# A change to a kernel

A Trainium2 kernel in raw Bass. Each change is traced through the code before it is run; then its result is given, and at the end why.

## The inputs

From the reference program:

~~~python
kernel_name = 'mk_perceiver_d1_seqx_r4_199f71'
~~~

The reference program's inputs, by name, type and shape:

~~~text
x: float32 [32, 64, 512]
ctx_2048: float32 [32, 256, 512]
mask_BxS2_bk0: bool [32, 256]
L0_attn_wq_a_w: float32 [384, 512]
L0_attn_wq_a_b: float32 [384]
L0_attn_q_norm_w: float32 [384]
L0_attn_wq_b_w: float32 [3072, 384]
L0_attn_wq_b_b: float32 [3072]
L0_attn_wkv_a_w: float32 [192, 512]
L0_attn_wkv_a_b: float32 [192]
L0_attn_kv_norm_w: float32 [128]
L0_attn_wkv_b_w: float32 [4096, 128]
L0_attn_wo_w: float32 [512, 2048]
L0_attn_wo_b: float32 [512]
L0_ffn_gate_w: float32 [512, 8]
L0_ffn_up_w: float32 [512, 2048]
L0_ffn_down_w: float32 [2048, 512]
L0_ffn_expert_weight: float32 [512, 512]
L0_ffn_ln_gamma: float32 [512]
L0_ffn_ln_beta: float32 [512]
~~~

## The kernel

This version passes the check below. Parts that the changes do not touch are left out, as marked.

~~~python
from contextlib import ExitStack
import concourse.bass as bass
from concourse import mybir
F32 = mybir.dt.float32
F32R = mybir.dt.float32r
BF16 = mybir.dt.bfloat16
U8 = mybir.dt.uint8
U16 = mybir.dt.uint16
ALU = mybir.AluOpType
ACT = mybir.ActivationFunctionType
AX_X = mybir.AxisListType.X
P = 128
BATCH, SEQ, HID, CTX = 32, 64, 512, 256
TOK = BATCH * SEQ
PAIRS = TOK // P
KH = HID // P
HEADS, QLR, KVLR, NOPE, ROPE, VD = 16, 384, 128, 128, 64, 128
KQ = QLR // P
QKD = NOPE + ROPE
ZW = QLR + KVLR + ROPE
QUADS, BLK = 4, 32
ZBLK = KQ + 2
ZB = QUADS * ZBLK * BLK
HP = HEADS // 2
VECTORS = HEADS + KQ
INTER, NEXP = 2048, 8
# ... lines 27 to 46 left out
class Area:
    def __init__(self, nc, stage, at, end):
        self.nc, self.stage, self.at, self.end = nc, stage, at, end
    def __call__(self, name, shape, dt=F32):
        t = self.nc.alloc_sbuf_tensor_at(self.stage + "_" + name, shape, dt, offset=self.at)
        self.at += room(shape, dt)
        assert self.at <= self.end, (name, self.at, self.end)
        return t
    def pair(self, name, shape):
        return self(name + "_hi", shape, F32R), self(name + "_lo", shape, F32R)
WQ_COLS = HEADS * QKD
RAW_A, RAW_B = 2 * HEADS * P + KQ * WQ_COLS + 6 * HID, 10 * HID
OVER_X = 10
class Memory:
    def __init__(self, nc):
        def at(name, shape, offset, dt=F32):
            return nc.alloc_sbuf_tensor_at("m_" + name, shape, dt, offset=offset)
        low = -(-nc.sbuf_base // 64) * 64
        base, top = low + 7168, 229344
        self.low = Area(nc, "m", low, base)
        end = top - 1792
        kept = Area(nc, "m", end, top)
        self.vec_rows, self.vec_cols = kept("vec_rows", [VECTORS + HP, P]), kept("vec_cols", [P, VECTORS])
        self.ident = kept("ident", [P, P])
        self.causal = kept("causal", [P, HEADS // 4 * 32])
        self.q_bias, self.rope_bias = kept("q_bias", [P, HEADS]), kept("rope_bias", [P, HP])
        self.neg_half, self.eps = kept("neg_half", [P, 4]), kept("eps", [P, 4])
        self.bias_cols = at("bias_cols", [P, HEADS, 35], low)
        self.bias_rows = at("bias_rows", [P, P], low + room([P, HEADS, 35]))
        tile = room([P, HID])
        half = room([P, HEADS * P])
        wq, wvo = room([P, KQ, WQ_COLS]), room([P, HEADS, HID])
        self.raw = at("raw", [P, RAW_A + RAW_B], base)
        self.keys_raw = self.raw[:, 0:HEADS * P].rearrange("p (h c) -> p h c", h=HEADS)
        self.values_raw = self.raw[:, HEADS * P:2 * HEADS * P].rearrange("p (h c) -> p h c", h=HEADS)
        self.wq_raw = self.raw[:, 2 * HEADS * P:2 * HEADS * P + KQ * WQ_COLS].rearrange("p (k n) -> p k n", k=KQ)
        self.out_raw = self.raw[:, 2 * HEADS * P + KQ * WQ_COLS:].rearrange("p (h n) -> p h n", h=HEADS)
        unit = [P, 6 * HEADS // 4 * 32]
        self.sc, self.pT_hi = at("sc", unit, base), at("pT_hi", unit, base, F32R)
        self.pT, self.pT_lo = at("pT", unit, base + room(unit)), at("pT_lo", unit, base + room(unit), F32R)
        self.by_sin1 = at("by_sin1", [P, 4 * P], base + 2 * room(unit))
        assert 2 * room(unit) + room([P, 4 * P]) <= half
        self.oT_hi = at("oT_hi", [P, HEADS // 4, 4 * P], base + half, F32R)
        self.wq_lo = at("wq_lo", [P, KQ, WQ_COLS], base + 2 * half, F32R)
        self.wvo_lo = at("wvo_lo", [P, HEADS, HID], base + 2 * half + wq, F32R)
        tail = base + 2 * half + wq + wvo
        self.x_tiles = tail - OVER_X * tile
        ctx = tail + (PAIRS - OVER_X) * tile
        self.loads = Area(nc, "m", tail, ctx)
        self.contexts = Area(nc, "x", ctx, ctx + 8 * KH * tile)
        self.rest = Area(nc, "x", ctx + 8 * KH * tile, end)
        self.wq_hi = at("wq_hi", [P, KQ, WQ_COLS], ctx, F32R)
        self.wvo_hi = at("wvo_hi", [P, HEADS, HID], ctx + wq, F32R)
        a = ctx + wq + wvo
        self.after = (a, end)
        def over(name, shape, offset, dt=F32):
            return nc.alloc_sbuf_tensor_at("f_" + name, shape, dt, offset=offset)
        def weight(name, shape, hi, lo):
            return (over(name + "_hi", shape, hi, F32R), over(name + "_raw", shape, lo), over(name + "_lo", shape, lo, F32R))
        self.up = weight("up", [P, KH, INTER], ctx, base + 2 * half)
        self.down = weight("down", [P, KI, HID], ctx + wq, base + 2 * half + wq)
        up = room([P, KH, INTER])
        quad, part, z_in = 4 * tile, KH // 2 * room([P, 4 * P]), room([P, 4, ZW + ROPE])
        self.x2 = over("x2", [P, 4, HID], tail)
        self.x_in = over("x_in", [P, 4 * QUADS, KH, BLK], a)
        self.xn = over("xn", [P, HID], tail + z_in)
        ex = room([P, KH, NEXP + HID])
        ex_at = a + quad
        self.ex = weight("ex", [P, KH, NEXP + HID], ex_at, ex_at + ex)
        self.h = over("h", [P, 2, 512], low)
        start, slots = ex_at + 2 * ex, 6 * tile
        self.hT = ([over(f"hT_hi{n}", [P, 4 * P], start + n * tile, F32R) for n in range(6)],
                   [over(f"hT_lo{n}", [P, 4 * P], base + n * tile, F32R) for n in range(6)])
        self.y = [over("y0", [P, HID], tail + quad), over("y1", [P, HID], base + slots),
                  over("y2", [P, HID], low + 2 * tile), over("y3", [P, HID], base + slots + tile)]
        self.gamma = over("gamma", [P, HID], start + slots)
        self.beta = over("beta", [P, HID], start + slots + tile)
        xnT_hi = over("xnT_hi", [P, KH, 4 * P], start + slots + 2 * tile, F32R)
        assert start + slots + 2 * tile + quad <= end
        self.row = over("row", [P, HID], start + slots + 2 * tile + quad)
# ... lines 127 to 135 stand in the diff
        self.top, self.scale = free("top", [P, 4, 8]), free("scale", [P, 4])
class Banks:
    def __init__(self, nc, ctx):
        (self.turn0, self.free, self.score, self.prob, self.turn1, self.read, self.z0, self.z1) = (
            ctx.enter_context(nc.psum_tensor("b_" + n, [P, 512], F32))
            for n in "turn0 free score prob turn1 read z0 z1".split())
        self.ring = [self.turn0, self.free, self.score, self.prob]
def stage_x(nc, ctx, A, scratch, mem, banks, w):
    sb, pair = mem.rest, mem.rest.pair
    x_all = nc.alloc_sbuf_tensor_at("x_x_all", [P, PAIRS, HID], F32, offset=mem.x_tiles)
    RING = 4
    ctxT = mem.contexts("ctxT", [P, RING, KH, 2 * CTX])
    ctx_in = mem.contexts("ctx_in", [P, RING, KH, HID])
    ident = mem.ident
    w_hi = sb("w_hi", [P, KH, ZW], F32R)
    w_raw = nc.alloc_sbuf_tensor_at("x_w_raw", [P, KH, ZW], F32, offset=sb.at)
    w_lo = sb("w_lo", [P, KH, ZW], F32R)
    zbuf = sb("zbuf", [P, 2, ZB])
    zblk = zbuf[:, :, 0:ZB - KVLR].rearrange("p a (r k j) -> p a r k j", r=QUADS, k=ZBLK - 1)
    zb = sb("zb", [P, 2, ZW])
    junk = sb("junk", [P, QLR])
    rope_tmp = sb("rope_tmp", [P, 2, ROPE])
    small = sb("small", [P, 2 * ROPE + ZW + KVLR])
    cos, sin = small[:, 0:ROPE], small[:, ROPE:2 * ROPE]
    qkv_b, kv_w = small[:, 2 * ROPE:2 * ROPE + ZW], small[:, 2 * ROPE + ZW:]
    neg_half = mem.neg_half
    stats = [sb("stats0", [P, 6]), sb("stats1", [P, 6])]
    mean_var = [sb("mean_var0", [P, 2]), sb("mean_var1", [P, 2])]
    var_eps = [sb("var_eps0", [P, 1]), sb("var_eps1", [P, 1])]
    rstd = [sb("rstd0", [P, 1]), sb("rstd1", [P, 1])]
    shift = [sb("shift0", [P, 1]), sb("shift1", [P, 1])]
    negmax = sb("negmax", [P, 1])
    esum = sb("esum", [P, 1])
    rinv = sb("rinv", [P, 1])
    rvalid = sb("rvalid", [P, 1])
    ssq = sb("ssq", [P, 2])
    q_var = sb("q_var", [P, 2])
    q_rstd = sb("q_rstd", [P, 2])
    xnT1 = [pair("xnT1a", [P, KH, P]), pair("xnT1b", [P, KH, P])]
    xn1 = sb("xn1", [P, HID])
    probs = sb("probs", [P, CTX])
    pT = sb("pT", [P, CTX // P, P])
    xnT0 = sb("xnT0", [P, KH, P])
    xn0 = sb("xn0", [P, HID])
    picks = sb("picks", [P, PAIRS + CTX // P, P], U16)
    mask_u8 = sb("mask_u8", [BATCH, CTX], U8)
    b_turn0, b_turn1, b_score, b_prob, b_read = banks.turn0, banks.turn1, banks.score, banks.prob, banks.read
    b_z = [banks.z0, banks.z1]
    s = {n: ctx.enter_context(nc.semaphore("x_" + n)) for n in (
        "x_loaded0 x_loaded1 x_loaded2 x_loaded3 x_loaded4 x_loaded5 masks_loaded small_loaded w_loaded ctxT_first0 ctxT_first1 "
        "ctxT_loaded0 ctxT_loaded1 ctxT_loaded2 ctxT_loaded3 ctx_loaded0 ctx_loaded1 ctx_loaded2 ctx_loaded3 x1_first x1_rest "
        "z_stored0 z_stored1 pool_setup consts masks_built w_hi w_lo "
        "stats0 var0 eps0 rstd0 shift0 norm0 turned0 xT0 stats1 var1 eps1 rstd1 shift1 norm1 turned1 xT1_hi xT1_lo "
        "scored maxed exped inverted validated p_turned pT "
        "read x1_done z_made z_biased squared q_var q_rstd q_scaled z_parts z_kv z_rope").split()}
    x_t = A["x"].rearrange("(t b) s d -> t (b s) d", b=2)
    x1_t = scratch["x1"].rearrange("(t p) d -> t p d", p=P)
    z_t = scratch["z"].rearrange("(t p) d -> t p d", p=P)
    mask_rows = picks[:, PAIRS:].bitcast(BF16).rearrange("p a n -> p (a n)")
    XR = 6
    QUERIES_AT = (11, 12, 12, 13, 13, 13)
    ZH = ZW // 2
    def has(p):
        return 0 <= p < PAIRS
    def slots(slot):
        for p in range(PAIRS):
            slot(p, p % 2)
    def write_z(eng, p, par):
        eng.wait_ge(s["z_kv"], p + 1)
        eng.wait_ge(s["z_rope"], p + 1)
        eng.wait_ge(s["q_scaled"], p + 1)
        eng.dma_start(z_t[p], zbuf[:, par]).then_inc(s[f"z_stored{par}"], 16)
    def sync(sp):
        def load_x(p):
            if p >= XR:
                sp.wait_ge(s[f"x_loaded{p % XR}"], 16 * (p // XR))
            sp.dma_start(x_all[:, p], x_t[p]).then_inc(s[f"x_loaded{p % XR}"], 16)
        def load_ctxT(p):
            if p >= RING:
                sp.wait_ge(s["scored"], p - RING + 1)
# ... lines 216 to 270 left out
    def gpsimd(pool):
# ... lines 272 to 294 left out
        def rotate(p, par):
# ... lines 296 to 304 left out
            twice = [rope_tmp[:, n, :].rearrange("p (q j) -> p q j", j=BLK).unsqueeze(1).broadcast_to([P, 2, 2, BLK]) for n in range(2)]
# ... lines 306 to 323 left out
    def scalar(act):
        a = nc.scalar
        flat = "p k n -> p (k n)"
        def norm(k, p, dst, src):
            act.wait_ge(s[f"shift{k}"], p + 1)
            act.wait_ge(s[f"turned{k}"], p)
            a.activation(dst[:], src, ACT.Identity, scale=rstd[k][:], bias=shift[k][:]).then_inc(s[f"norm{k}"], 1)
        def turned0(p):
            act.wait_ge(s["turned0"], p + 1)
            act.wait_ge(s["scored"], p)
            a.copy(xnT0[:].rearrange(flat), b_turn0[:]).then_inc(s["xT0"], 1)
        def turned1_hi(p, par):
# ... lines 336 to 338 left out
            a.copy(xnT1[par][0][:].rearrange(flat), b_turn1[:]).then_inc(s["xT1_hi"], 1)
# ... lines 340 to 344 left out
        def turned_probs(p):
            act.wait_ge(s["p_turned"], p + 1)
            act.wait_ge(s["read"], p)
            a.copy(pT[:].rearrange(flat), b_prob[:, 0:CTX]).then_inc(s["pT"], 1)
# ... lines 349 to 382 left out
    def vector(dve):
# ... lines 384 to 386 left out
        def split(lo, src, hi, done):
            v.tensor_tensor(lo, src, hi.bitcast(F32), ALU.subtract).then_inc(done, 1)
# ... lines 389 to 475 left out
    def tensor(pe):
        t = nc.tensor
        def turn(dst, src, n=KH):
# ... lines 479 to 489 left out
        def project(p, par):
# ... lines 491 to 494 left out
            for n in range(2):
                pe.wait_ge(s["z_biased"], 2 * p)
                cols = slice(ZH * n, ZH * n + ZH)
                for k in range(KH):
                    mm = mm3(nc, b_z[n][:, 0:ZH], (xnT1_hi[:, k], xnT1_lo[:, k]), (w_hi[:, k, cols], w_lo[:, k, cols]),
                             k == 0, k == KH - 1)
                mm.then_inc(s["z_made"], 1)
        def score(p):
# ... lines 503 to 509 left out
            for k in range(KH):
                if p == 0 and k % 2 == 0:
                    pe.wait_ge(s[f"ctxT_first{k // 2}"], 16)
                for b in range(2):
                    rows = slice(SEQ * b, SEQ * b + SEQ)
                    mm = t.matmul(b_score[rows, 0:CTX], xnT0[:, k, rows], ctxT[:, p % RING, k, CTX * b:CTX * b + CTX],
                                  start=False, stop=k == KH - 1)
# ... lines 517 to 550 left out
        return dict(read=read, project=project, turn1=turn1)
# ... lines 552 to 554 left out
    def over(eng):
        for par in range(2):
            eng.wait_ge(s[f"z_stored{par}"], 8 * PAIRS)
    return dict(sync=sync, gpsimd=gpsimd, scalar=scalar, vector=vector, tensor=tensor,
                tiles_stored=tiles_stored, over=over, s=s)
def stage_m(nc, ctx, A, scratch, mem, banks, w, x):
# ... lines 561 to 570 left out
    assert PARTS == QUADS and QB == BLK
    def sem_set(names):
        return {n: ctx.enter_context(nc.semaphore("m_" + n)) for n in names.split()}
# ... lines 574 to 576 left out
    z_in = load("z_in", [P, PARTS * T4, ZBLK, BLK])
# ... lines 578 to 594 left out
    def part(c):
# ... lines 596 to 598 left out
    z_loaded = ctx.enter_context(nc.semaphore("m_z_loaded"))
    kv_loaded = ctx.enter_context(nc.semaphore("m_kv_loaded"))
    KV_LOADS, Z_LOADS = 16 * PARTS, 32 * PARTS
    def load_z(sp, g):
        for r in range(QUADS):
            wide = (ZBLK - 1) * BLK
            sp.dma_start(z_in[part(r), :, 0:ZBLK - 1].rearrange("p n k j -> p n (k j)"),
                         z_rows[g][:, :, wide * r:wide * r + wide]).then_inc(z_loaded, 16)
            sp.dma_start(z_in[part(r), :, ZBLK - 1], z_rows[g][:, :, ZB - KVLR + BLK * r:ZB - KVLR + BLK * r + BLK]).then_inc(z_loaded, 16)
    def load_kv(sp, g):
        for c in range(PARTS):
            sp.dma_start(kv_raw[part(c)], z_values[g, c][:, :, ZB - KVLR:]).then_inc(kv_loaded, 16)
# ... lines 611 to 638 left out
    def sync(sp):
# ... lines 640 to 648 left out
        def store_x2(g):
            sp.wait_ge(s["x2_done"], T4 * UNITS * (g + 1))
            for c in range(PARTS):
                sp.dma_start(x2_t[g, c], x1[part(c)]).then_inc(s["x2_stored"], 16)
# ... lines 653 to 659 left out
        def load_x1(g):
            for c in range(PARTS):
                sp.dma_start(x1[part(c)], x1_t[g, c]).then_inc(s["x1_loaded"], 16)
# ... lines 663 to 682 left out
    def gpsimd(pool):
# ... lines 684 to 686 left out
        for c in range(PARTS):
            rows = causal[part(c)].rearrange("p (h k) -> p h k", k=QB)
# ... lines 689 to 699 left out
        def latent(g, k):
            pool.wait_ge(s["zq_hi"], KQ * g + k + 1)
            q.tensor_tensor(zT_lo[:, k], zT[:, k], zT_hi[:, k].bitcast(F32), ALU.subtract).then_inc(s["zq_lo"], 1)
# ... lines 703 to 725 left out
    def scalar(act):
        a = nc.scalar
        def latent(g, k):
# ... lines 729 to 731 left out
            a.copy(zT_hi[:, k], zT[:, k]).then_inc(s["zq_hi"], 1)
        def values(g):
            act.wait_ge(kv_loaded, KV_LOADS * (g + 1))
            act.wait_ge(s["pv"], UNITS * g)
            a.copy(kv_hi[:], kv_raw[:]).then_inc(s["kv_hi"], 1)
# ... lines 737 to 741 left out
        def probs(u):
            act.wait_ge(s["p_turned"], u + 1)
            act.wait_ge(s["pv"], u)
            a.copy(pT_hi[:], pT[:]).then_inc(s["pT_hi"], 1)
        def out(u):
            act.wait_ge(s["pv"], u + 1)
            act.wait_ge(s["projected"], T4 * u)
            for c in (2, 3, 0, 1):
                a.copy(of_part(oT_hi, c), b_o[c][:].rearrange("p (t h q) -> p t h q", t=T4, h=HU)).then_inc(s["oT_hi"], 1)
# ... lines 751 to 778 left out
    def vector(dve):
        v = nc.vector
        def split(lo, src, hi, done):
            v.tensor_tensor(lo, src, hi.bitcast(F32), ALU.subtract).then_inc(done, 1)
# ... lines 783 to 833 left out
        def shift(u):
# ... lines 835 to 838 left out
            v.tensor_tensor(rows, rows, mx[:].rearrange("p b w h -> p (b w h)").unsqueeze(2).broadcast_to([P, BLOCKS, QB]),
                            ALU.subtract).then_inc(s["shifted"], 1)
# ... lines 841 to 907 left out
    def tensor(pe):
# ... lines 909 to 946 left out
        def weigh(g, u, last=False):
# ... lines 948 to 952 left out
            for b in range(2):
                for n, (kv, p) in enumerate(((kv_hi, pT_lo), (kv_lo, pT_hi), (kv_hi, pT_hi))):
                    for k in range(2):
                        cols = slice(2 * P * b + P * k, 2 * P * b + 2 * P)
                        of = slice(3 * P * b + 2 * P * k, 3 * P * b + 2 * P + P * k)
                        for c in range(PARTS):
                            mm = t_.matmul(b_o[c][:, cols], kv[part(c), 2 * b + k], p[part(c), of],
                                           start=n == 0 and k == 0, stop=n == 2 and k == 1)
            mm.then_inc(s["pv"], 1)
        def scores(g, u):
# ... lines 963 to 972 left out
            for b in range(2):
                for k in range(2):
                    for h in range(2):
                        for c in range(PARTS):
                            t_.matmul(b_s[h][part(c), cols(b, k)], keys_all[:, 0, 2 * b + k, c], queries(qT[:, h::2], b, k, c),
                                      start=b == 0 and k == 0, stop=False)
            for b in range(2):
                for k in range(2):
                    for h in range(2):
                        for c in range(PARTS):
                            of = slice(SEQ * h, SEQ * h + SEQ)
                            mm = t_.matmul(b_s[h][part(c), cols(b, k)], keys_all[of, 1, 2 * b + k, c], queries(qpe[of], b, k, c),
# ... lines 985 to 1021 left out
class Weights:
# ... lines 1023 to 1030 left out
    def __init__(self, nc, ctx, A, mem, banks):
# ... lines 1032 to 1034 left out
        self.s = {n: ctx.enter_context(nc.semaphore("w_" + n)) for n in
                  "vec_loaded keys_loaded raw_loaded last_loaded turned cols cleared filled hi lo biased q_bias rope".split()}
# ... lines 1037 to 1050 left out
    def load_raw(self, sp, first, n, done):
        sp.dma_start(self.mem.raw[:, first:first + n], self.A["attn_raw"][:, first:first + n]).then_inc(self.s[done], 16)
# ... lines 1053 to 1063 left out
    def turn_vectors(self, pe):
        pe.wait_ge(self.s["vec_loaded"], 16)
        self.nc.tensor.transpose(self.banks.free[:, 0:VECTORS + HP], self.vec_rows[:],
                                 self.mem.ident[0:VECTORS + HP, 0:VECTORS + HP]).then_inc(self.s["turned"], 1)
# ... lines 1068 to 1084 left out
    def columns(self, dve):
        dve.wait_ge(self.s["turned"], 1)
# ... lines 1087 to 1113 left out
    def scalar(self, act):
# ... lines 1115 to 1120 left out
        def values_hi(j):
            act.wait_ge(s["filled"], self.KEY_FILLS + j + 1)
            a.copy(mem.wvo_hi[:, j], self.bank(self.KEY_FILLS + j)[:]).then_inc(s["hi"], 1)
        return dict(keys_hi=keys_hi, values_hi=values_hi)
    def vector(self, dve):
        v, s, mem = self.nc.vector, self.s, self.mem
        def keys_lo(f):
            dve.wait_ge(s["hi"], f + 1)
            k, cols = f % KQ, self.key_cols(f)
            v.scalar_tensor_tensor(mem.wq_lo[:, k, cols], self.bank(f)[:], self.q_norm[:, k:k + 1], mem.wq_hi[:, k, cols].bitcast(F32),
                                   ALU.mult, ALU.subtract).then_inc(s["lo"], 1)
        def bias():
            dve.wait_ge(s["biased"], 2)
            turned = self.banks.free[:, P:2 * P].rearrange("p (c n) -> p c n", c=4)[:, :, 0:HEADS // 4]
            v.tensor_copy(mem.q_bias[:].rearrange("p (a c) -> p c a", c=4), turned).then_inc(s["q_bias"], 1)
        def values_lo(j):
            f = self.KEY_FILLS + j
            dve.wait_ge(s["hi"], f + 1)
            v.tensor_tensor(mem.wvo_lo[:, j], self.bank(f)[:], mem.wvo_hi[:, j].bitcast(F32), ALU.subtract).then_inc(s["lo"], 1)
        return dict(keys_lo=keys_lo, bias=bias, values_lo=values_lo)
    def gpsimd(self, pool):
        g, s, mem = self.nc.gpsimd, self.s, self.mem
        def rope_scaled(n):
            pool.wait_ge(s["raw_loaded"], 16 * self.RAW_LOADS)
            pool.wait_ge(s["cols"], 3)
            raw = mem.wq_raw[:, :, self.rope_cols(n)]
            g.tensor_tensor(raw, raw, self.q_norm.unsqueeze(2).broadcast_to([P, KQ, HEADS * ROPE // self.ROPE_ROUNDS]),
# ... lines 1148 to 1151 left out
        def rope_lo(n):
            pool.wait_ge(s["rope"], 3 + 2 * n)
            g.tensor_tensor(mem.wq_lo[:, :, self.rope_cols(n)], mem.wq_raw[:, :, self.rope_cols(n)],
                            mem.wq_hi[:, :, self.rope_cols(n)].bitcast(F32), ALU.subtract).then_inc(s["rope"], 1)
        return dict(rope_scaled=rope_scaled, rope_hi=rope_hi, rope_lo=rope_lo)
def stage_f(nc, ctx, A, scratch, out, mem, banks, m):
# ... lines 1158 to 1165 left out
    def sem_set(names):
        return {n: ctx.enter_context(nc.semaphore("f_" + n)) for n in names.split()}
    up_hi, up_raw, up_lo = mem.up
    down_hi, down_raw, down_lo = mem.down
    ex_hi, ex_raw, ex_lo = mem.ex
    x_in, row, xnT_raw = mem.x_in, mem.row, mem.xnT_raw
    x2, xn, h, y, gamma, beta = mem.x2, mem.xn, mem.h, mem.y, mem.gamma, mem.beta
    xnT_hi, xnT_lo = mem.xnT
# ... lines 1174 to 1182 left out
    xn_rows = scratch["x1"].rearrange("(g j c i) d -> g j i c d", j=T4, c=QUADS, i=BLK)
    def quad(r):
        return slice(BLK * r, BLK * r + BLK)
# ... lines 1186 to 1190 left out
    s = sem_set("x2_loaded row_loaded small out_stored xn_stored x_in_loaded stats0 var0 eps0 rstd0 norm0 "
                "stats1 var1 eps1 rstd1 scaled1 turned xT_hi xT_lo up relu squared h_hi h_lo "
# ... lines 1193 to 1208 left out
    for c in range(UP_CHUNKS):
        parts[f"up{c}"] = (cols_of(up_hi, c), cols_of(up_raw, c), cols_of(up_lo, c), [(cols_of(up_raw, c), up_t[c])])
# ... lines 1211 to 1215 left out
    w_loaded = [ctx.enter_context(nc.semaphore(f"f_w_loaded{n}")) for n in range(FLIGHT)]
    loaded_after = [16 * sum(len(chunks[d][3]) for d in range(c % FLIGHT, c + 1, FLIGHT)) for c in range(CHUNKS)]
    def sync(sp):
# ... lines 1219 to 1222 left out
        def block_row(g, j):
            if g > 1 and j == 0:
                sp.wait_ge(s["turned"], T4 * g)
            sp.dma_start(xn_t[g, j], xn[:]).then_inc(s["xn_stored"], 16)
            sp.wait_ge(s["xn_stored"], 16 * (rows_before(g, j) + 1))
            for r in range(QUADS):
                sp.dma_start(x_in[quad(r), QUADS * j:QUADS * j + QUADS].rearrange("p c k n -> p c (k n)"),
# ... lines 1230 to 1244 left out
        def groups():
            for g in range(GROUPS):
                if g:
                    sp.wait_ge(s["out_done"], T4 * g)
                    sp.dma_start(out_t[g - 1], x2[:]).then_inc(s["out_stored"], 16)
                    sp.wait_ge(s["out_stored"], 16 * g)
                    load_x2(g)
                if g < LAST:
                    load_row(g + 1, 0)
                    for j in range(T4):
                        sp.wait_ge(s["norm0"], T4 * (g + 1) + j + 1)
                        if j + 1 < T4:
                            load_row(g + 1, j + 1)
                        block_row(g + 1, j)
            for j in range(T4):
                sp.wait_ge(s["out_done"], T4 * LAST + j + 1)
                sp.dma_start(out_t[LAST][:, j], x2[:, j]).then_inc(s["out_stored"], 16)
            sp.wait_ge(s["out_stored"], 16 * (LAST + T4))
        return dict(load_x2=load_x2, load_weights=load_weights, load_small=load_small, second_x2=second_x2, groups=groups)
    def gpsimd(pool):
        q = nc.gpsimd
        def rsqrt(k, g):
            pool.wait_ge(s[f"var{k}"], T4 * (g + 1))
            q.tensor_tensor(ve[k][:], mv[k][:, :, 1], eps[:], ALU.add).then_inc(s[f"eps{k}"], 1)
            pool.wait_ge(s[f"eps{k}"], g + 1)
            q.tensor_tensor(rstd[k][:], ve[k][:], neg_half[:], ALU.pow).then_inc(s[f"rstd{k}"], 1)
        def rsqrt_row(g, j):
            pool.wait_ge(s["var0"], T4 * g + j + 1)
            q.tensor_tensor(ve[0][:, j:j + 1], mv[0][:, j, 1:2], eps[:, 0:1], ALU.add).then_inc(s["eps0"], 1)
            pool.wait_ge(s["eps0"], rows_before(g, j) + 2)
            q.tensor_tensor(rstd[0][:, j:j + 1], ve[0][:, j:j + 1], neg_half[:, 0:1], ALU.pow).then_inc(s["rstd0"], 1)
        def rsqrt_last(j):
            pool.wait_ge(s["var1"], T4 * LAST + j + 1)
            q.tensor_tensor(ve[1][:, j:j + 1], mv[1][:, j, 1:2], eps[:, 0:1], ALU.add).then_inc(s["eps1"], 1)
            pool.wait_ge(s["eps1"], LAST + j + 1)
            q.tensor_tensor(rstd[1][:, j:j + 1], ve[1][:, j:j + 1], neg_half[:, 0:1], ALU.pow).then_inc(s["rstd1"], 1)
        def low_part(g, c):
            k = KI * g + c
            if k == 0:
                pool.wait_ge(m["s"]["pv"], m["ALL"])
            if k == 4:
                pool.wait_ge(m["s"]["projected"], 4 * m["ALL"])
            pool.wait_ge(s["h_hi"], k + 1)
            q.tensor_tensor(hT_lo[k % 6][:], h[:, k % 2], hT_hi[k % 6][:].bitcast(F32), ALU.subtract).then_inc(s["h_lo"], 1)
        def add_beta(g, j):
            pool.wait_ge(s["small"], 32)
            if g:
                pool.wait_ge(s["x2_loaded"], 16 * (g + 1))
            else:
                pool.wait_ge(s["norm0"], T4)
            q.tensor_tensor(x2[:, j], x2[:, j], beta[:], ALU.add).then_inc(s["x2_beta"], 1)
        def group(g):
            for c in range(KI):
                low_part(g, c)
                first = 11 if g else 6
                if 10 <= c < 10 + T4 and g < LAST:
                    rsqrt_row(g + 1, c - 10)
                if first <= c < first + T4:
                    add_beta(g, c - first)
            if g < LAST:
                rsqrt(1, g)
            else:
                for j in range(T4):
                    rsqrt_last(j)
        def groups():
            for g in range(GROUPS):
                group(g)
        return dict(rsqrt=rsqrt, groups=groups)
    def scalar(act):
        a = nc.scalar
        def round_weights(c):
            hi, raw, _, _ = chunks[c]
            if ORDER[c] == "ex":
                act.wait_ge(m["s"]["projected"], 4 * m["ALL"])
            act.wait_ge(w_loaded[c % FLIGHT], loaded_after[c])
            a.copy(hi, raw).then_inc(s["w_hi"], 1)
        def turned(g, j):
            act.wait_ge(s["turned"], j + 1)
            a.copy(xnT_hi[:, :, P * j:P * j + P], first_t[j][:].rearrange("p (k n) -> p k n", k=KH)).then_inc(s["xT_hi"], 1)
        def turned_row(g, k):
# ... lines 1325 to 1331 stand in the diff
            if k >= 2:
                act.wait_ge(s["h_lo"], k - 1)
            a.activation(h[:, k % 2], bank_u(k)[:], ACT.Relu).then_inc(s["relu"], 1)
        def h_round(g, c):
            k = KI * g + c
            act.wait_ge(s["squared"], k + 1)
            if k >= 6:
                act.wait_ge(s["down"], steps_done(k - 6))
            a.copy(hT_hi[k % 6][:], h[:, k % 2]).then_inc(s["h_hi"], 1)
        def weigh(g, j):
            act.wait_ge(s["sum2"], T4 * g + j + 1)
            if g:
                act.wait_ge(s["out_done"], T4 * g)
            a.activation(y[j][:, 0:HALF], b_e[:, NEXP:NEXP + HALF], ACT.Copy, scale=scale[:, j:j + 1]).then_inc(s["weighted"], 1)
            a.activation(y[j][:, HALF:], b_g[:, 0:HALF], ACT.Copy, scale=scale[:, j:j + 1]).then_inc(s["weighted"], 1)
        def chunk(g, c):
            relu(g, c)
            h_round(g, c)
            if c in EXPERT:
                weigh(g, EXPERT[c])
        def tail(g):
            if g < LAST:
                for k in range(KH):
                    turned_row(g + 1, k)
        def groups():
            for g in range(1, GROUPS):
                for c in range(KI):
                    chunk(g, c)
                tail(g)
        return dict(round_weights=round_weights, turned=turned, relu=relu, h_round=h_round, chunk=chunk, tail=tail, groups=groups)
    def vector(dve):
        v = nc.vector
        def var(k, g, j, src):
            v.bn_stats(stats[k][:, j], src).then_inc(s[f"stats{k}"], 1)
            dve.wait_ge(s[f"stats{k}"], T4 * g + j + 1)
            v.bn_aggr(mv[k][:, j], stats[k][:, j]).then_inc(s[f"var{k}"], 1)
        def first_var(g, j):
            if g:
                dve.wait_ge(s["row_loaded"], 16 * (rows_before(g, j) + 1))
                var(0, g, j, row[:])
            else:
                dve.wait_ge(s["x2_loaded"], 16)
                var(0, g, j, x2[:, j])
        def norm0(g, j):
            dve.wait_ge(s["rstd0"], 1)
            if j:
                dve.wait_ge(s["turned"], j)
            v.tensor_scalar(xn[:], x2[:, j], mv[0][:, j, 0:1], rstd[0][:, j:j + 1],
                            ALU.subtract, ALU.mult).then_inc(s["norm0"], 1)
        def norm_row(g, j):
            dve.wait_ge(s["rstd0"], rows_before(g, j) + 2)
            dve.wait_ge(s["turned"], T4)
            if rows_before(g, j):
                dve.wait_ge(s["xn_stored"], 16 * rows_before(g, j))
            v.tensor_scalar(xn[:].rearrange("p (r k n) -> p r k n", r=QUADS, k=KH), row[:].rearrange("p (k r n) -> p r k n", k=KH, r=QUADS),
                            mv[0][:, j, 0:1], rstd[0][:, j:j + 1], ALU.subtract, ALU.mult).then_inc(s["norm0"], 1)
        def turn_row(g, k):
# ... lines 1389 to 1398 stand in the diff
            v.tensor_tensor(lo, raw, hi.bitcast(F32), ALU.subtract).then_inc(s["w_lo"], 1)
        def turned(g, j):
            dve.wait_ge(s["xT_hi"], T4 * g + j + 1)
            tok = slice(P * j, P * j + P)
            v.tensor_tensor(xnT_lo[:, :, :, tok], first_t[j][:].rearrange("p (a k n) -> p a k n", a=2, k=KH // 2),
                            xnT_hi[:, :, tok].bitcast(F32).rearrange("p (a k) n -> p a k n", a=2), ALU.subtract).then_inc(s["xT_lo"], 1)
        def square(g, c):
            k = KI * g + c
            dve.wait_ge(s["relu"], k + 1)
            v.tensor_tensor(h[:, k % 2], h[:, k % 2], h[:, k % 2], ALU.mult).then_inc(s["squared"], 1)
        def gate(g, j):
            dve.wait_ge(s["expert"], T4 * g + j + 1)
            v.max(top[:, j], b_e[:, 0:NEXP]).then_inc(s["top"], 1)
            dve.wait_ge(s["top"], T4 * g + j + 1)
            if g:
                dve.wait_ge(s["weighted"], 2 * T4 * g)
            v.tensor_tensor(scale[:, j:j + 1], top[:, j, 0:1], top[:, j, 1:2], ALU.add).then_inc(s["sum2"], 1)
        def add_down(g, j):
            dve.wait_ge(s["down"], STEPS * g + STEPS - T4 + j + 1)
            dve.wait_ge(s["weighted"], 2 * (T4 * g + j + 1))
            v.tensor_tensor(y[j][:], b_d[j][:], y[j][:], ALU.add).then_inc(s["summed"], 1)
            dve.wait_ge(s["summed"], T4 * g + j + 1)
            if g:
                dve.wait_ge(s["eps1"], g)
            var(1, g, j, y[j][:])
        def scale_gamma(g, j):
            dve.wait_ge(s["small"], 32)
            dve.wait_ge(s["var1"], T4 * g + j + 1)
            v.scalar_tensor_tensor(y[j][:], y[j][:], mv[1][:, j, 0:1], gamma[:], ALU.subtract, ALU.mult).then_inc(s["scaled1"], 1)
        def finish(g, j):
            dve.wait_ge(s["x2_beta"], T4 * (g + 1))
            dve.wait_ge(s["rstd1"], g + 1 if g < LAST else LAST + j + 1)
            dve.wait_ge(s["scaled1"], T4 * g + j + 1)
            v.scalar_tensor_tensor(x2[:, j], y[j][:], rstd[1][:, j:j + 1], x2[:, j],
                                   ALU.mult, ALU.add).then_inc(s["out_done"], 1)
        def chunk(g, c):
            square(g, c)
            if g and c < T4:
                scale_gamma(g - 1, c)
            if g and T4 <= c < 2 * T4:
                finish(g - 1, c - T4)
            if 11 <= c < 11 + T4 and g < LAST:
                norm_row(g + 1, c - 11)
            if 10 <= c < 10 + T4 and g < LAST:
                first_var(g + 1, c - 10)
            if c in EXPERT:
                gate(g, EXPERT[c])
        def tail(g):
            if g < LAST:
                for k in range(KH):
                    turn_row(g + 1, k)
            for j in range(T4):
                if g < LAST:
                    split_row(g + 1, j)
                add_down(g, j)
                if g == LAST:
                    scale_gamma(g, j)
                    if j:
                        finish(g, j - 1)
            if g == LAST:
                finish(g, T4 - 1)
        def groups():
            for g in range(1, GROUPS):
                for c in range(KI):
                    chunk(g, c)
                tail(g)
        return dict(first_var=first_var, norm0=norm0, split_weights=split_weights, turned=turned, square=square,
                    chunk=chunk, tail=tail, groups=groups)
    def tensor(pe):
        t = nc.tensor
        def turn(g, j):
            pe.wait_ge(s["norm0"], T4 * g + j + 1)
            if g and j < 2:
                pe.wait_ge(s["weighted"], 2 * T4 * g)
            elif j:
                pe.wait_ge(s["xT_lo"], T4 * g + j - 1 if g else 1)
            for k in range(KH):
                last = t.transpose(first_t[j][:, P * k:P * k + P], xn[:, P * k:P * k + P], ident[:])
            last.then_inc(s["turned"], 1)
        def up(g, c):
            k = KI * g + c
            if c == 0:
                pe.wait_ge(s["xT_lo"], T4 * (g + 1))
            if g == 0 and c % 2 == 0:
                pe.wait_ge(s["w_lo"], AT[f"up{c // 2}"] + 1)
# ... lines 1484 to 1486 left out
            for n in range(KH):
                mm = mm3(nc, bank_u(k)[:], (up_hi[:, n, cols], up_lo[:, n, cols]),
                         (xnT_hi[:, n], xnT_lo[:, n // 2, n % 2]), n == 0, n == KH - 1)
            mm.then_inc(s["up"], 1)
        def expert(g, j):
# ... lines 1492 to 1496 left out
            for k in range(KH):
                mm3(nc, b_e[:, 0:NEXP + HALF], (xnT_hi[:, k, cols], xnT_lo[:, k // 2, k % 2, cols]),
                    (ex_hi[:, k, 0:NEXP + HALF], ex_lo[:, k, 0:NEXP + HALF]), k == 0, k == KH - 1)
            for k in range(KH):
                mm = mm3(nc, b_g[:, 0:HALF], (xnT_hi[:, k, cols], xnT_lo[:, k // 2, k % 2, cols]),
                         (ex_hi[:, k, NEXP + HALF:], ex_lo[:, k, NEXP + HALF:]), k == 0, k == KH - 1)
# ... lines 1503 to 1519 left out
        def chunk(g, c):
            up(g, c)
# ... lines 1522 to 1539 left out
        return dict(turn=turn, up=up, chunk=chunk, tail=tail, groups=groups)
    return dict(s=s, sync=sync, gpsimd=gpsimd, scalar=scalar, vector=vector, tensor=tensor, CHUNKS=CHUNKS)
def program(nc, A, scratch, out):
    with ExitStack() as ctx:
        mem, banks = Memory(nc), Banks(nc, ctx)
        weights = Weights(nc, ctx, A, mem, banks)
        X = stage_x(nc, ctx, A, scratch, mem, banks, weights)
        M = stage_m(nc, ctx, A, scratch, mem, banks, weights, X)
        F = stage_f(nc, ctx, A, scratch, out, mem, banks, M)
        L = PAIRS - 1
        G, U = PAIRS // 4 - 1, HEADS * PAIRS // 16 - 1
        block = ctx.enter_context(nc.Block())
        @block.sync
        def _(sp):
# ... lines 1554 to 1561 left out
            X["over"](sp)
# ... lines 1563 to 1609 left out
        def _(act):
# ... lines 1611 to 1638 left out
            X["over"](act)
# ... lines 1640 to 1645 left out
            f["turned"](0, 0)
            f["turned"](0, 1)
            m["probs"](U - 1)
            f["turned"](0, 2)
            f["turned"](0, 3)
# ... lines 1651 to 1672 left out
        def _(dve):
# ... lines 1674 to 1703 left out
            X["over"](dve)
# ... lines 1705 to 1717 left out
            f["turned"](0, 0)
            f["norm0"](0, 1)
            m["residual"](G, U - 2, 0)
            f["turned"](0, 1)
# ... lines 1722 to 1724 left out
            f["turned"](0, 2)
            f["norm0"](0, 3)
            m["residual"](G, U - 2, 2)
            f["turned"](0, 3)
# ... lines 1729 to 1760 left out
        def _(pe):
# ... lines 1762 to 1795 left out
            pe.wait_ge(F["s"]["xT_lo"], 4)
# ... lines 1797 to 1800 left out
            f["up"](0, 0)
            f["up"](0, 1)
# ... lines 1803 to 1805 left out
            f["up"](0, 2)
# ... lines 1807 to 1830 left out
def laid_out(inputs):
    import numpy as np
    ctx = np.asarray(inputs["ctx_2048"])
# ... lines 1834 to 1838 left out
    return {
# ... lines 1840 to 1842 left out
        "ctx_rows": ctx.reshape(PAIRS, 2, 2, P, HID).transpose(0, 3, 1, 2, 4).reshape(PAIRS, P, KH, HID),
        "ctx_turned": ctx.reshape(PAIRS, 2, CTX, KH, P).transpose(0, 4, 3, 1, 2).reshape(PAIRS, P, KH, 2 * CTX),
# ... lines 1845 to 1868 left out
~~~

## The check

Each version is built for the chip and then run in the instruction-level simulator with its race detector on. The run must end, and the outputs must be finite and agree with the reference within bounds. A version can fail by a data race, a semaphore race, a deadlock, NaN or inf, wrong values, a read of memory that it has not written, or a refusal by the build. The simulator fills memory that was never written with NaN and refuses most reads of bytes that still belong to an earlier tile.

## Change 1, to the kernel above

~~~diff
--- before.py
+++ after.py
@@ -127,9 +127,8 @@
         assert start + slots + 3 * tile + quad <= end + room([VECTORS + HP, P])
         at_lo = base + 2 * half + up
         xnT_lo = over("xnT_lo", [P, 2, (ctx + up - at_lo) // 4], at_lo, F32R)
-        raw = over("xnT_raw", [P, 2, (ctx + up - at_lo) // 4], at_lo)
+        self.xnT_raw = [over(f"xnT_raw{n}", [P, KH // 2, 4 * P], at_lo + n * (ctx + up - at_lo) // 2) for n in range(2)]
         self.xnT = (xnT_hi, xnT_lo[:, :, 0:part // 4].rearrange("p a (k n) -> p a k n", k=KH // 2))
-        self.xnT_raw = raw[:, :, 0:part // 4].rearrange("p a (k n) -> p a k n", k=KH // 2)
         free = Area(nc, "f", low + 3 * tile + 5 * room([P, 6 * HEADS // 4]), base)
         self.stats, self.mv = ([free(f"{name}{n}", [P, 4, width]) for n in range(2)] for name, width in (("stats", 6), ("mv", 2)))
         self.ve, self.rstd = ([free(f"{name}{n}", [P, 4]) for n in range(2)] for name in ("ve", "rstd"))
@@ -1325,7 +1324,7 @@
             act.wait_ge(s["turned"], T4 * g + k + 1)
             act.wait_ge(s["up"], KI * g)
             act.wait_ge(s["expert"], T4 * g)
-            a.copy(xnT_hi[:, k], xnT_raw[:, k // 2, k % 2]).then_inc(s["xT_hi"], 1)
+            a.copy(xnT_hi[:, k], xnT_raw[k // 2][:, k % 2]).then_inc(s["xT_hi"], 1)
         def relu(g, c):
             k = KI * g + c
             act.wait_ge(s["up"], k + 1)
@@ -1389,10 +1388,10 @@
             dve.wait_ge(s["x_in_loaded"], 16 * QUADS * T4 * g)
             dve.wait_ge(s["up"], KI * g)
             dve.wait_ge(s["expert"], T4 * g)
-            v.transpose(xnT_raw[:, k // 2, k % 2].rearrange("p (n i) -> p n i", i=BLK), x_in[:, :, k]).then_inc(s["turned"], 1)
+            v.transpose(xnT_raw[k // 2][:, k % 2].rearrange("p (n i) -> p n i", i=BLK), x_in[:, :, k]).then_inc(s["turned"], 1)
         def split_row(g, k):
             dve.wait_ge(s["xT_hi"], T4 * g + k + 1)
-            v.tensor_tensor(xnT_lo[:, k // 2, k % 2], xnT_hi[:, k].bitcast(F32), xnT_hi[:, k].bitcast(F32), ALU.subtract).then_inc(s["xT_lo"], 1)
+            v.tensor_tensor(xnT_lo[:, k // 2, k % 2], xnT_raw[k // 2][:, k % 2], xnT_hi[:, k].bitcast(F32), ALU.subtract).then_inc(s["xT_lo"], 1)
         def split_weights(c):
             dve.wait_ge(s["w_hi"], c + 1)
             hi, raw, lo, _ = chunks[c]
~~~

### Trace

1. Hunks in order.
 - Memory: `xnT_raw` stops being a view of one `raw` tensor at `at_lo` and becomes two [P, 2, 512] F32 tensors, at `at_lo + n * (ctx + up - at_lo) // 2`.
 - `turned_row` (ScalarE): reads `xnT_raw[k // 2][:, k % 2]`; the same waits and `xT_hi`.
 - `turn_row` (VectorE): writes the same new name; increments `turned`.
 - `split_row`: input 0 changes from `xnT_hi` to `xnT_raw`; output is still `xnT_lo`, increments `xT_lo`.

2. Addresses relative to `base`: half = 2048·4 = 8192, tile = 2048, wq = 3·3072·4 = 36864, wvo = 32768, up = 4·2048·4 = 32768. So `at_lo` = 16384+32768 = 49152; `tail` = 16384+36864+32768 = 86016; `ctx` = 86016+6·2048 = 98304; `ctx + up` = 131072. The difference is 81920.

3. The old tensor is [P, 2, 81920//4] floats, so its dim-1 stride is 81920 bytes. Part 0 was at 49152 and part 1 at 131072. Each is a 4096-byte gap: 49152..53248 before `down_lo` (16384+36864 = 53248), and 131072..135168 before `down_hi` (98304+36864 = 135168). `xnT_lo` still uses both.

4. New part 0: 49152..53248, unchanged. New part 1: n=1 gives 81920//2 = 40960, so 90112..94208. Who owns those bytes? `self.x2 = over("x2", [P, 4, HID], tail)` spans 86016..94208, and `x2[:, 2]` starts at 90112. New part 1 is exactly `x2[:, 2:4]`. `y[0]` begins at 94208 and is clear.

5. Is `x2` dead when part 1 is written? In VectorE `tail(g)`, for g < 3, `turn_row(g+1, 2)` writes 90112..92160 and `turn_row(g+1, 3)` writes 92160..94208. `finish(g, j)` runs in the next group at chunks 4..7 and reads `x2[:, j]` as the residual plus beta. For g=0, `x2[:, 2]` and `x2[:, 3]` are replaced by transposed normalised activations before `finish(0, 2)` and `finish(0, 3)`. Outputs for those rows would be finite but wrong. No reload intervenes: `load_x2(1)` follows `out_done` ≥ 4.

6. Is that write at least ordered against GpSimd's `add_beta`, which reads and writes `x2[:, j]`? For g=0 it is issued after low parts 6..9. Later `low_part` increments `h_lo`, and `relu` with k=15 waits `h_lo` ≥ 14, which is reached at c=13, after those adds. VectorE's `square(0,15)` waits that relu. Group 0 is ordered along that chain, if completion of the later pool operation covers the earlier ones.

7. Group 1: `first = 11`, so `add_beta(1, 2)` follows `low_part(1, 13)` and `add_beta(1, 3)` follows `low_part(1, 14)`. `relu(1,15)` has k=31 and waits `h_lo` ≥ 30, reached by k=29, c=13. That precedes both adds. `turn_row(2, 3)` waits `x_in_loaded`, `up` ≥ 32 and `expert` ≥ 8; `x2_beta` is in none of them.

8. Does `x_in_loaded` close it? The last `block_row` depends on `norm_row(2,3)`, which waits `rstd0` from `rsqrt_row(2,3)` at c=13. In the pool loop that comes before `add_beta(1, 2)`, so it does not cover either add. `up` for c=15 precedes relu 15, hence cannot depend on `low_part` 15, the only later `h_lo` increment after `add_beta(1, 3)`. The expert waits on the tensor queue are left out; VectorE's gates finish inside the chunks before the tail, and no printed line there carries the add. The pair is therefore unordered: GpSimd read and write of `x2[:, 3]` against VectorE's transpose write. The Trainium skill's overview says engines run in parallel and synchronize only through semaphores.

9. `split_row`: raw is now separate from `xnT_lo` for part 1, in place for part 0. `hi` is ready by `xT_hi`; raw − hi is a legitimate low part where the former hi − hi gave 0. Both SBUF inputs start at partition 0. The new operand adds no fault, and raw is written by `turn_row` before its first read.

10. The later `finish(1, 2)` write to the same bytes comes after `split_row(2, 2)` and `split_row(2, 3)`, which wait for ScalarE's reads by `xT_hi`; TensorE's `up(2, 0)` waits for their `xT_lo`, ScalarE's `relu(2, 0)` for that `up`, and VectorE's `square(2, 0)`, ahead of `finish(1, 2)`, for that relu. That side closes.

11. Ranking: the clobbered residual is certain but shows only when the output is compared at the end. The unordered overlap with `add_beta(1, 3)` is met during the run, in group 1's tail, by a detector that looks for missing order. Forecast: a data race is reported first, with wrong values the close alternative.

Verdict before the run: it fails with a data race (chance of passing: 3 in 100).

### Result

The version read memory that it had not written, or went out of bounds.

~~~text
RuntimeError: Attempt to read data for sbuf tensor f_x2_76 (id: 33) accessed memory that's potentially conflicting with
  - f_xnT_raw1_105 (line 103, 
~~~

## Trying a fix

Steps 4 and 5 found this fault: `f_xnT_raw1_105` covers `x2[:, 2:4]`, so a read of `f_x2_76` (id 33) conflicts; the message is cut after line 103. The repair must drop `// 2` from the byte offset, putting part 1 at `ctx + up`, over `xnT_lo`'s second part.

~~~diff
--- before.py
+++ after.py
@@ -128,5 +128,5 @@
         at_lo = base + 2 * half + up
         xnT_lo = over("xnT_lo", [P, 2, (ctx + up - at_lo) // 4], at_lo, F32R)
-        self.xnT_raw = [over(f"xnT_raw{n}", [P, KH // 2, 4 * P], at_lo + n * (ctx + up - at_lo) // 2) for n in range(2)]
+        self.xnT_raw = [over(f"xnT_raw{n}", [P, KH // 2, 4 * P], at_lo + n * (ctx + up - at_lo)) for n in range(2)]
         self.xnT = (xnT_hi, xnT_lo[:, :, 0:part // 4].rearrange("p a (k n) -> p a k n", k=KH // 2))
         free = Area(nc, "f", low + 3 * tile + 5 * room([P, 6 * HEADS // 4]), base)
~~~

Part 1 moves to 131072..135168 from `base`, between the end of `up_hi` and the start of `down_hi`, so `x2` keeps its rows. Both parts then share bytes with `xnT_lo`, and `split_row` subtracts in place, with each raw element read before its slot is overwritten; `split_weights` works the same way. The copies to `xnT_hi` finish first by `xT_hi`. The remaining risk is a left-out line; a pass is likely. Chance of passing: 92 in 100.

The patched version passed the check.

The pass confirms that `xnT_raw[1]` at `ctx + up` leaves `x2` alone, and the patch cures the fault. It adds no wait and gives up no part of the change: two raw tensors and the raw − hi subtraction both stay. The pass covers them together, so the subtraction is not proven alone, nor is the unordered pair of step 8 shown to arise; the patched version was not run on a chip.

## Why change 1 failed

The deciding rule is the check's own: most reads are refused when their bytes have passed to another tensor. Before the change, the dim-1 stride of the single raw tensor placed part 1 in the gap before `down_hi`. The `// 2` in the new offset halved that stride, from 81920 bytes to 40960; Python applies `//` before `+`, so `at_lo` itself was not halved. A chip would be harmed too: residual rows are overwritten before they are added.

The trace in hindsight. Step 11 went wrong in ranking: it called the clobbered residual something that "shows only when the output is compared at the end". That assumed the simulator lets the read through, although the check refuses such reads. Step 5 already had one: `finish(0, 2)`, at chunk 6 of group 1, before group 1's tail where the supposed race would arise. The message names no reading instruction, so that reader is likely, not proven. A certain refusal stood ahead of a possible race.

Step 7's race against `add_beta(1, 3)` rested on printed waits only; no run shows it. It belongs to the overlap, so the patched version, with part 1 away from `x2`, does not have it. Step 6 leaned on completion of a later Pool operation covering earlier ones. The Trainium skill's GPSIMD Engine Reference supports that: each Q7 core finishes its share of one instruction before it starts the next, and an instruction completes when all eight cores are done. What that page denies is that one Pool instruction may, without a wait, read what another core wrote in the one before.

To carry over. When a view is split into separately placed tensors, compute each new byte range, `//` precedence included, and list every named tensor in it. If another tensor's live data is there, most reads through the old name after the new tensor is written meet the ownership refusal before any output comparison.
